# A change to a kernel

A Trainium2 kernel in Tile. Each change is traced through the code before it is run; then its result is given, and at the end why.

## The inputs

From the reference program:

~~~python
kernel_name = 'mk_decoder_postln_d2_seqx_r4_847a3f'
~~~

The reference program's inputs, by name, type and shape:

~~~text
x: float32 [16, 128, 512]
ctx_512: float32 [16, 128, 128]
L0_attn_wq: float32 [512, 512]
L0_attn_bq: float32 [512]
L0_attn_wk: float32 [128, 512]
L0_attn_bk: float32 [128]
L0_attn_wv: float32 [128, 512]
L0_attn_bv: float32 [128]
L0_attn_wo: float32 [512, 512]
L0_attn_bo: float32 [512]
L0_xattn_Wq: float32 [2048, 512]
L0_xattn_w_kc_q: float32 [16, 128, 384]
L0_xattn_w_kc_kv: float32 [16, 128, 128]
L0_xattn_W_qr: float32 [16, 384, 64]
L0_xattn_W_kr: float32 [16, 128, 64]
L0_xattn_Wo: float32 [512, 2048]
L0_ffn_w1: float32 [1408, 512]
L0_ffn_w2: float32 [1408, 512]
L0_ffn_w3: float32 [512, 1408]
L1_attn_Wqkv: float32 [512, 1536]
L1_attn_bqkv: float32 [1536]
L1_attn_Wout: float32 [512, 512]
L1_attn_bout: float32 [512]
L1_attn_slopes: float32 [16]
L1_xattn_Wq: float32 [512, 512]
L1_xattn_Wkv_expand: float32 [1024, 128]
L1_xattn_Wout: float32 [512, 512]
L1_ffn_gate_weight: float32 [8, 512]
L1_ffn_gate_up_weights: float32 [8, 704, 512]
L1_ffn_down_weights: float32 [8, 512, 352]
L1_ffn_shared_gate_up: float32 [1408, 512]
L1_ffn_shared_down: float32 [512, 704]
~~~

## The kernel

This version passes the check below. Parts that the changes do not touch are left out, as marked.

~~~python
import math
from contextlib import ExitStack
import numpy as np
import concourse.bass as bass
import concourse.tile as tile
from concourse import mybir
from concourse._compat import with_exitstack
from concourse.bass_types import dram_disjoint_views
from concourse.masks import make_identity
F32 = mybir.dt.float32
F32R = mybir.dt.float32r
AF = mybir.ActivationFunctionType
ALU = mybir.AluOpType
AX = mybir.AxisListType
P = 128
NB = 16
D = 512
KC = D // P
H = 16
HD = 32
KV = 4
DC = 128
R = 64
DCQ = 384
F0 = 1408
NF0 = F0 // P
NP = 8
PW = D * F0 // P // NP
E = 8
FE = 352
NX = E + 2
ECH = (128, 128, 96)
RAW = D + DCQ + 3 * R + DC + D
EW = KC * 2 * FE + 3 * D
NT = 2 * NB + E - 1
NEG = -1.0e30
EPS = 1e-5
@with_exitstack
def decoder_kernel(ctx: ExitStack, tc: tile.TileContext, a: dict, out: bass.AP):
    nc = tc.nc
    const = ctx.enter_context(tc.tile_pool(name="const", bufs=1))
    xp = ctx.enter_context(tc.tile_pool(name="x", bufs=1))
    small = ctx.enter_context(tc.tile_pool(name="small", bufs=6))
    dram = ctx.enter_context(tc.tile_pool(name="dram", bufs=1, space=bass.MemoryType.DRAM))
    class Banks:
        guard = None
        def share(self, **banks):
            self.close()
            self.guard = tc.tile_pool(
                name="psum", bufs=1, space=bass.MemoryType.PSUM, reuse_waits="tile"
            )
            self.pool, self.banks = self.guard.__enter__(), banks
        def close(self):
            if self.guard is not None:
                self.guard.__exit__(None, None, None)
    psum = Banks()
    def bank(tag, shape, name):
        return psum.pool.tile(shape, F32, tag=tag, name=name, bufs=psum.banks[tag])
    psum.share(mm=2, sc=4, pt=2)
    ident = const.tile([P, P], F32, tag="ident", name="ident")
    make_identity(nc, ident)
    nhalf = const.tile([P, 1], F32, tag="nhalf", name="nhalf")
    nc.gpsimd.memset(nhalf, -0.5)
    ones = const.tile([P, P], F32, tag="ones", name="ones")
    nc.gpsimd.memset(ones, 1.0)
    def load_const(name, shape, src, pool=const):
        t = pool.tile(shape, F32, tag=name, name=name)
        nc.sync.dma_start(t, src)
        return t
    x = [xp.tile([P, D], F32, tag=f"x{b}", name=f"x{b}") for b in range(NB)]
    def load_x(b0, b1):
        for b in range(b0, b1):
            nc.sync.dma_start(x[b], a["x"][b])
    def bc(t, n):
        return t.unsqueeze(1).broadcast_to([t.shape[0], n, t.shape[1]])
    def bc4(t, n):
        return t.unsqueeze(1).broadcast_to([t.shape[0], n, t.shape[1], t.shape[2]])
    def spread(t, n):
        return t.unsqueeze(2).broadcast_to([t.shape[0], t.shape[1], n])
    def statistics(b, engine=nc.gpsimd):
        st = small.tile([P, 6], F32, tag="st", name="st")
        nc.vector.bn_stats(st, x[b])
        mv = small.tile([P, 2], F32, tag="mv", name="mv")
        nc.vector.bn_aggr(mv, st)
        ve = small.tile([P, 1], F32, tag="ve", name="ve")
        engine.tensor_scalar(ve, mv[:, 1:2], EPS, None, ALU.add)
        rstd = small.tile([P, 1], F32, tag="rstd", name="rstd")
        nc.gpsimd.tensor_tensor(rstd, ve, nhalf, ALU.pow)
        return mv[:, 0:1], rstd
    def layernorm(b):
        mean, rstd = statistics(b)
        nc.vector.tensor_scalar(x[b], x[b], mean, rstd, ALU.subtract, ALU.mult)
    def transpose_x(xT, b, at):
        tr = bank("mm", [P, KC, P], "tr")
        for k in range(KC):
            nc.tensor.transpose(tr[:, k, :], x[b][:, k * P : (k + 1) * P], ident)
        nc.scalar.copy(xT[:, :, at : at + P], tr)
    def chain(tasks, name, pairs, then):
        got = {}
        def one(n, lhsT, rhs):
            if n == 0:
                got["p"] = bank("mm", [P, D], name)
            nc.tensor.matmul(got["p"], lhsT=lhsT, rhs=rhs, start=(n == 0), stop=(n == len(pairs) - 1))
            if n == len(pairs) - 1:
                then(got["p"])
        for n, (lhsT, rhs) in enumerate(pairs):
            tasks.append((0.86, lambda n=n, lhsT=lhsT, rhs=rhs: one(n, lhsT, rhs)))
    def project_out(oT, wo, b):
        po = bank("mm", [P, D], "po")
        for c in range(KC):
            nc.tensor.matmul(po, lhsT=oT[:, c, :], rhs=wo[:, c, :], start=(c == 0), stop=(c == KC - 1))
        nc.vector.tensor_tensor(x[b], x[b], po, ALU.add)
        layernorm(b)
    class Pipeline:
        def __init__(self, lags):
            self.lags, self.items, self.n = lags, [], 0
        def step(self):
            for stage, lag in sorted(enumerate(self.lags), key=lambda s: s[1]):
                i = self.n - lag
                if 0 <= i < len(self.items):
                    self.items[i][stage]()
            self.n += 1
        def push(self, stages):
            self.items.append(stages)
            self.step()
        def drain(self):
            for _ in range(max(self.lags)):
                self.step()
    class Softmax:
        def __init__(self, pool, sc, mask, p=None):
            self.pool, self.sc, self.mask, self.p = pool, sc, mask, p
        def start(self):
            src = self.sc
            if self.mask is not None:
                src = self.pool.tile([P, 4, P], F32, tag="t", name="t", bufs=3)
                nc.vector.tensor_tensor(src, self.sc, bc(self.mask, 4), ALU.add)
            nmx = small.tile([P, 4], F32, tag="nmx", name="nmx")
            nc.vector.tensor_reduce(nmx, src, axis=AX.X, op=ALU.max, negate=True)
            self.sm = small.tile([P, 4], F32, tag="sm", name="sm")
            if self.p is None:
                self.p = self.pool.tile([P, 4, P], F32, tag="p", name="p", bufs=5)
# ... lines 142 to 145 left out
        def finish(self):
            rs = small.tile([P, 4], F32, tag="rs", name="rs")
            nc.vector.reciprocal(rs, self.sm)
            nc.gpsimd.tensor_tensor(self.p, self.p, spread(rs, P), ALU.mult)
        def turn(self):
            pt = bank("pt", [P, 4, P], "pt")
            for j in range(4):
                nc.tensor.transpose(pt[:, j, :], self.p[:, j, :], ident)
            self.pT = self.pool.tile([P, 4, P], F32, tag="pT", name="pT", bufs=5)
            nc.vector.tensor_copy(self.pT, pt)
    class Share:
        def __init__(self, tasks, parts):
            self.tasks, self.parts, self.part, self.at, self.spent = tasks, parts, 0, 0, 0.0
            self.cost = sum(c for c, _ in tasks)
        def deal(self):
            self.part += 1
            upto = self.cost * self.part / self.parts
            while self.at < len(self.tasks) and (self.spent < upto - 0.5 or self.part >= self.parts):
                cost, run = self.tasks[self.at]
                run()
                self.spent += cost
                self.at += 1
        def rest(self):
            self.parts = self.part
            self.deal()
    def attend(pool, mask, wo, prepare, score, value):
        held = {}
        share = Share(prepare(0), 1)
        share.deal()
        late = []
        for n in range(NB + 2):
# ... lines 177 to 183 left out
            if n >= 2:
                av = bank("pt", [P, KC, P], "av")
                value(av, n - 2, [s.pT for s in held.pop(n - 2)])
                oT = pool.tile([P, KC, P], F32, tag="oT", name="oT", bufs=2)
# ... lines 188 to 200 left out
    GB = 4
    TG = GB * P
    NG = NB // GB
    p2w = tc.tile_pool(name="p2w", bufs=1, side="right")
    p2w_ = p2w.__enter__()
    wqr = p2w_.tile([P, KC, H * R], F32, tag="wqr", name="wqr")
    mT = [p2w_.tile([P, D], F32, tag=f"mT{h}", name=f"mT{h}") for h in range(H)]
    wkr = p2w_.tile([P, H * R], F32, tag="wkr", name="wkr")
    def fold(pool, i, raw, take):
        ch = pool.tile([P, 2, R], F32, tag="ch", name="ch", bufs=2)
        def inner():
            pc = bank("mm", [P, 2, R], "pc")
            for j in range(2):
                for q in range(3):
                    nc.tensor.matmul(
                        pc[:, j, :], lhsT=raw[:, j, D + q * P : D + (q + 1) * P],
                        rhs=raw[:, j, D + DCQ + q * R : D + DCQ + (q + 1) * R], start=(q == 0), stop=(q == 2),
                    )
            nc.vector.tensor_copy(ch, pc)
        def behind(j):
            o = D + DCQ + 3 * R
            pm = bank("mm", [P, D], "pm")
            nc.tensor.matmul(pm, lhsT=raw[:, j, o : o + DC], rhs=raw[:, j, o + DC : o + DC + D], start=True, stop=True)
            take(mT[2 * i + j], pm)
        def outer():
            pg = bank("mm", [P, KC, 2, R], "pg")
            for k in range(KC):
                for j in range(2):
                    nc.tensor.matmul(
                        pg[:, k, j, :], lhsT=raw[:, j, k * P : (k + 1) * P], rhs=ch[:, j, :], start=True, stop=True
                    )
            nc.vector.tensor_copy(wqr[:, :, i * P : (i + 1) * P], pg.rearrange("p k j r -> p k (j r)"))
        return [(1.4, inner), (0.86, lambda: behind(0)), (0.86, lambda: behind(1)), (1.9, outer)]
    with tc.tile_pool(name="p1", bufs=1) as p1:
        wr = p1.tile([P, KC, 640], F32, tag="wr", name="wr")
        wv = p1.tile([P, KC, P], F32, tag="wv", name="wv")
        cols = p1.tile([P, 4, 5], F32, tag="cols", name="cols")
        bv = p1.tile([P, P], F32, tag="bv", name="bv")
        bo = p1.tile([P, D], F32, tag="bo", name="bo")
        wo = p1.tile([P, KC, D], F32, tag="wo", name="wo")
        br = p1.tile([P, 5], F32, tag="br", name="br")
        b2 = p1.tile([P, 5], F32, tag="b2", name="b2")
        with tc.tile_pool(name="p1a", bufs=1, side="right") as p1a:
            rsn = p1a.tile([P, 640], F32, tag="rsn", name="rsn")
            nc.sync.dma_start(rsn, a["rope_s"].partition_broadcast(P))
            rc = p1a.tile([P, 640], F32, tag="rc", name="rc")
            nc.sync.dma_start(rc, a["rope_c"].partition_broadcast(P))
            w = p1a.tile([P, KC, 640], F32, tag="w", name="w")
# ... lines 249 to 258 left out
            for c in range(5):
                at = slice(c * P, (c + 1) * P)
                t1 = p1a.tile([P, KC, 4, 2, 16], F32, tag="t1", name="t1", bufs=2)
# ... lines 262 to 276 left out
        LATE = H // 2 - 2
# ... lines 278 to 280 left out
        rawp = tc.tile_pool(name="raw", bufs=2, side="right", reuse_waits="tile")
        rawp_ = rawp.__enter__()
        def folds(i0, i1):
            tasks = []
            for i in range(i0, i1):
                raw = rawp_.tile([P, 2, RAW], F32, tag="raw", name=f"raw{i}")
                nc.sync.dma_start(raw, a["l0x_raw"][i].rearrange("p (h n) -> p h n", h=2))
                tasks += fold(p1, i, raw, nc.scalar.copy)
            return tasks
        groups = {}
        def prepare(g):
            if g == NG:
                return folds(2, LATE)
            xT = p1.tile([P, KC, TG], F32, tag="xT", name="xT")
            qkT = p1.tile([P, 5, TG], F32, tag="qkT", name="qkT", bufs=2)
            v = p1.tile([P, GB, P], F32, tag="v", name="v", bufs=2)
            groups[g] = qkT, v
            tasks = []
            def turn(i):
                transpose_x(xT, g * GB + i, i * P)
                nc.gpsimd.tensor_tensor(x[g * GB + i], x[g * GB + i], bo, ALU.add)
# ... lines 302 to 308 left out
            def values_in(i):
                if i == 0:
                    got["pv"] = bank("mm", [P, GB, P], "pv")
                for k in range(KC):
                    nc.tensor.matmul(
                        got["pv"][:, i, :], lhsT=xT[:, k, i * P : (i + 1) * P], rhs=wv[:, k, :],
                        start=(k == 0), stop=(k == KC - 1),
                    )
                if i == GB - 1:
                    nc.vector.tensor_tensor(v, got["pv"], bc(bv, GB), ALU.add)
            tasks += [(0.93, lambda i=i: values_in(i)) for i in range(GB)]
            return tasks + (folds(g - 2, g - 1) if g >= 2 else [])
        def score(sc, n):
            qkT = groups[n // GB][0]
            toks = slice(n % GB * P, (n % GB + 1) * P)
            for j in range(4):
                for c in range(KV):
                    rows = slice(c * HD, (c + 1) * HD)
                    nc.tensor.matmul(sc[c][:, j, :], lhsT=qkT[rows, j, toks], rhs=qkT[rows, 4, toks], start=True, stop=True)
        def value(av, n, pT):
            v = groups[n // GB][1]
            for c in range(KV):
                rows = slice(c * HD, (c + 1) * HD)
                nc.tensor.matmul(av[rows], lhsT=v[:, n % GB, rows], rhs=pT[c], start=True, stop=True)
        attend(p1, mask1, wo, prepare, score, value)
        rawp.__exit__(None, None, None)
    pre_pool = tc.tile_pool(name="pre", bufs=2, reuse_waits="tile")
    pre = pre_pool.__enter__()
    class Ternary:
        def __init__(self, pool):
            self.pool, self.w, self.part, self.th = pool, {}, {}, {}
        def load(self, n, q, pool):
            raw = pool.tile([P, PW], F32, tag="piece", name="piece", bufs=2)
            nc.sync.dma_start(raw, a[f"l0f_w{n + 1}"][:, q * PW : (q + 1) * PW])
            return raw
        def add(self, n, q):
            raw = self.load(n, q, self.pool)
            if q == 0:
                self.part[n] = self.pool.tile([P, NP], F32, tag="part", name="part", bufs=2)
# ... lines 348 to 350 left out
            if q == NP - 1:
                one = small.tile([P, 1], F32, tag="one", name="one")
# ... lines 353 to 355 left out
                th = const.tile([P, 2], F32, tag=f"th{n}", name=f"th{n}")
                mean = small.tile([P, 1], F32, tag="mean", name="mean")
# ... lines 358 to 361 left out
        def cut(self, n, q, pool):
            raw = self.load(n, q, pool)
            if q == 0:
                home = pre if n < 2 else pool
                self.w[n] = home.tile([P, F0 * KC], F32R, tag="pre" if n < 2 else "w3", name=f"ffn_w{n}")
            out = self.w[n][:, q * PW : (q + 1) * PW]
            nc.vector.tensor_scalar(out, raw, self.th[n][:, 1:2], None, ALU.is_lt)
            nc.vector.scalar_tensor_tensor(out, raw, self.th[n][:, 0:1], out, ALU.is_gt, ALU.subtract)
    with tc.tile_pool(name="p2", bufs=1, reuse_waits="tile") as p2:
        psum.share(mm=2, sc=2, av=4)
# ... lines 372 to 374 left out
        Q = P // 4
        dkv = dram.tile([NB, P, DC], F32, tag="dkv", name="dkv")
        hd = DC // 2
        def rotate(g):
            blocks = slice(g * GB, (g + 1) * GB)
            ct = p2.tile([P, GB, DC], F32, tag="ct", name="ct")
            nc.sync.dma_start(ct, a["ctx"][blocks].rearrange("b l d -> l b d"))
            kvr = p2.tile([P, GB, DC], F32, tag="kvr", name="kvr")
            t2 = p2.tile([P, GB, DC], F32, tag="t2", name="t2")
            nc.gpsimd.tensor_tensor(t2[:, :, 0:hd], ct[:, :, hd:DC], bc(s2[:, 0:hd], GB), ALU.mult)
            nc.gpsimd.tensor_tensor(t2[:, :, hd:DC], ct[:, :, 0:hd], bc(s2[:, hd:DC], GB), ALU.mult)
            nc.gpsimd.tensor_tensor(kvr, ct, bc(c2, GB), ALU.mult)
            nc.gpsimd.tensor_tensor(kvr, kvr, t2, ALU.add)
            nc.sync.dma_start(dkv[blocks].rearrange("b l d -> l b d"), kvr)
            return kvr
        def context(g, kvr):
            reps = []
            for i in range(GB):
                rep = p2.tile([P, 4, DC], F32, tag="rep", name="rep", bufs=GB + 1)
# ... lines 394 to 401 left out
            kvT = p2.tile([P, TG], F32, tag="kvT", name="kvT")
            nc.scalar.copy(kvT, pk.rearrange("p b l -> p (b l)"))
            xT = p2.tile([P, KC, TG], F32, tag="xT", name="xT")
# ... lines 405 to 407 left out
        def project(xT, kvT, half):
            qT = p2.tile([P, 4, TG], F32, tag="qT", name="qT")
            kT = p2.tile([P, 4, TG], F32, tag="kT", name="kT")
# ... lines 411 to 420 left out
        class Heads:
            def __init__(self, b, half, qT, kT, rep):
# ... lines 423 to 431 left out
                p = p2.tile([P, 2, 4, P], F32, tag="p", name="p", bufs=2)
                self.turned = p2.tile([P, 8, 4, Q], F32, tag="pT", name="pT", bufs=2)
# ... lines 434 to 437 left out
            def turn(self):
                p = self.p
                for par, s in enumerate(self.soft):
                    s.finish()
                    nc.vector.transpose(
                        self.turned[:, 4 * par : 4 * par + 4].rearrange("p h k q -> p (h k q)"),
                        p[:, par].rearrange("p h k -> p (h k)"),
                    )
            def values(self):
                av = [bank("av", [P, 8, Q], "av") for _ in range(4)]
                for kj in range(4):
                    for qi in range(4):
                        rows = slice(qi * Q, (qi + 1) * Q)
                        nc.tensor.matmul(
                            av[qi], lhsT=self.rep[rows, kj, :], rhs=self.turned[rows, :, kj, :],
                            start=(kj == 0), stop=(kj == 3),
                        )
                self.cc = p2.tile([P, 8, P], F32, tag="cc", name="cc", bufs=2)
                for qi in range(4):
                    nc.scalar.copy(self.cc[:, :, qi * Q : (qi + 1) * Q], av[qi])
# ... lines 458 to 472 left out
        for i in range(LATE, H // 2):
            raw = pre.tile([P, 2, RAW], F32, tag="pre", name=f"raw{i}")
# ... lines 475 to 503 left out
    psum.share(mm=2, sc=3, pt=2, av=1)
    wq4 = []
    with tc.tile_pool(name="p3", bufs=1) as p3:
        w1, w2 = (tern.w[n].rearrange("p (k f) -> p k f", k=KC) for n in range(2))
        def inputs(g):
            xh = p3.tile([P, KC, TG], F32R, tag="xh", name="xh", bufs=2)
            xl = p3.tile([P, KC, TG], F32R, tag="xl", name="xl", bufs=2)
            def one(i):
                at = slice(i * P, (i + 1) * P)
                tr = bank("mm", [P, KC, P], "tr")
                for k in range(KC):
                    nc.tensor.transpose(tr[:, k, :], x[g * GB + i][:, k * P : (k + 1) * P], ident)
                nc.scalar.copy(xh[:, :, at], tr)
                nc.vector.tensor_tensor(xl[:, :, at], tr, xh[:, :, at], ALU.subtract)
            return (xh, xl), [lambda i=i: one(i) for i in range(GB)]
        xs, todo = inputs(0)
# ... lines 520 to 524 left out
        for g in range(NG):
# ... lines 526 to 529 left out
            for f in range(NF0):
# ... lines 531 to 541 left out
                sg = p3.tile([P, TG], F32, tag="sg", name="sg", bufs=2)
                nc.scalar.activation(sg, pa, AF.Sigmoid)
                ht = p3.tile([P, TG], F32, tag="ht", name="ht", bufs=2)
                nc.vector.tensor_tensor(ht, sg, pb, ALU.mult)
                hh = p3.tile([P, TG], F32R, tag="hh", name="hh", bufs=NF0 + 1)
                nc.scalar.copy(hh, ht)
                hl = p3.tile([P, TG], F32R, tag="hl", name="hl", bufs=NF0 + 1)
# ... lines 549 to 553 left out
            else:
                for n in range(2):
                    t = pre.tile([P, 2, 3 * D], F32, tag="pre", name=f"wq4{n}")
# ... lines 557 to 569 left out
    p5w = tc.tile_pool(name="p5w", bufs=1, side="right")
    p5w_ = p5w.__enter__()
    with tc.tile_pool(name="p4", bufs=1) as p4:
        diff = load_const("diff", [P, P], a["diff_t"], p5w_)
        maskT = load_const("maskT", [P, P], a["mask_t"], p5w_)
        nsl = p4.tile([P, H], F32, tag="nsl", name="nsl")
        nc.sync.dma_start(nsl, a["l1a_slopes"].partition_broadcast(P))
        nc.vector.tensor_scalar(nsl, nsl, -1.0, None, ALU.mult)
        bcol = p4.tile([P, 8], F32, tag="bcol", name="bcol")
        nc.sync.dma_start(bcol, a["l1a_bcol"])
        bv4 = p4.tile([P, D], F32, tag="bv4", name="bv4")
        nc.sync.dma_start(bv4, a["l1a_bv"].partition_broadcast(P))
        bo4 = p4.tile([P, D], F32, tag="bo4", name="bo4")
        nc.sync.dma_start(bo4, a["l1a_bo"].partition_broadcast(P))
        dec = []
        wo4 = p5w_.tile([P, KC, D], F32, tag="wo4", name="wo4")
        nc.sync.dma_start(wo4, a["l1a_wo"])
        wqo5 = p5w_.tile([P, 2, KC, D], F32, tag="wqo5", name="wqo5")
        nc.sync.dma_start(wqo5, a["l1x_wqo"])
        wkv5 = p5w_.tile([P, 2 * D], F32, tag="wkv5", name="wkv5")
        nc.sync.dma_start(wkv5, a["l1x_wkv"])
        causal = load_const("causal", [P, P], a["causal"], p5w_)
        def load_context(g):
            ct = p5w_.tile([P, GB, DC], F32, tag="ct", name="ct", bufs=2)
            nc.sync.dma_start(ct, a["ctx"][g * GB : (g + 1) * GB].rearrange("b l d -> l b d"))
            return ct
        ct0 = load_context(0)
        psum.share(mm=2, sc=4, av=2)
        pipe = Pipeline((0, 1, 2))
        for g in range(NG):
            xT = p4.tile([P, KC, TG], F32, tag="xT", name="xT", bufs=2)
            for i in range(GB):
                transpose_x(xT, g * GB + i, i * P)
                nc.gpsimd.tensor_tensor(x[g * GB + i], x[g * GB + i], bo4, ALU.add)
            if g == 0:
                for j in range(4):
                    dj = p4.tile([P, 4, P], F32, tag=f"dec{j}", name=f"dec{j}")
                    for c in range(4):
                        h = 4 * c + j
                        nc.scalar.activation(dj[:, c, :], diff, AF.Exp, scale=nsl[:, h : h + 1])
                    nc.gpsimd.tensor_tensor(dj, dj, bc(maskT, 4), ALU.mult)
                    dec.append(dj)
            qkT = p4.tile([P, 8, TG], F32, tag="qkT", name="qkT", bufs=2)
            for c in range(8):
# ... lines 614 to 620 left out
            for i in range(GB):
# ... lines 622 to 627 left out
                v = p4.tile([P, D], F32, tag="v", name="v", bufs=6)
                nc.vector.tensor_tensor(v, pv, bv4, ALU.add)
                vs.append(v)
            for i in range(GB):
                toks = slice(i * P, (i + 1) * P)
                mine = {}
                def scores(qkT=qkT, toks=toks, mine=mine):
                    sc = [bank("sc", [P, 4, P], "sc") for _ in range(4)]
                    for c in range(4):
                        for j in range(4):
                            rows = slice(j * HD, (j + 1) * HD)
                            nc.tensor.matmul(
                                sc[j][:, c, :], lhsT=qkT[rows, 4 + c, toks], rhs=qkT[rows, c, toks],
                                start=True, stop=True,
                            )
                    mine["sT"] = []
                    for j in range(4):
                        sT = p4.tile([P, 4, P], F32, tag="sT", name="sT", bufs=8)
                        nc.vector.tensor_tensor(sT, sc[j], dec[j], ALU.mult)
                        mine["sT"].append(sT)
                def values(v=vs[i], mine=mine):
                    av = bank("av", [P, KC, P], "av")
                    for c in range(4):
                        for j in range(4):
                            h = 4 * c + j
                            nc.tensor.matmul(
                                av[j * HD : (j + 1) * HD, c, :], lhsT=v[:, h * HD : (h + 1) * HD],
                                rhs=mine["sT"][j][:, c, :], start=True, stop=True,
                            )
                    oT = p4.tile([P, KC, P], F32, tag="oT", name="oT", bufs=2)
                    nc.scalar.copy(oT, av)
                    mine["oT"] = oT
                pipe.push((scores, values, lambda mine=mine, b=g * GB + i: project_out(mine["oT"], wo4, b)))
        pipe.drain()
    pre_pool.__exit__(None, None, None)
    moe = ctx.enter_context(tc.tile_pool(name="moe", bufs=1))
    shared = []
    for n in range(2):
        t = moe.tile([P, EW], F32, tag=f"sw{n}", name=f"sw{n}")
        shared.append(t)
    slots_x = dram.tile([NT * P, D], F32, tag="slots_x", name="slots_x")
    slots_y = dram.tile([NT * P, D], F32, tag="slots_y", name="slots_y")
    with tc.tile_pool(name="p5", bufs=1) as p5:
        gate = load_const("gate", [P, KC, E], a["l1f_gate"], moe)
        irev = load_const("irev", [P, E], a["irev"], moe)
        before = moe.tile([P, P], F32, tag="before", name="before")
        nc.vector.tensor_tensor(before, maskT, ident, ALU.subtract)
        count = moe.tile([P, NB + NT + 1], mybir.dt.int32, tag="count", name="count")
        nc.gpsimd.iota(count[:, 0:NB], [[P, NB]], base=0, channel_multiplier=0)
        nc.gpsimd.iota(count[:, NB : NB + NT], [[1, NT]], base=0, channel_multiplier=0)
        nc.gpsimd.iota(count[:, NB + NT :], [[1, 1]], base=0, channel_multiplier=1)
        ramp = moe.tile([P, NB + NT + 1], F32, tag="ramp", name="ramp")
        nc.vector.tensor_copy(ramp, count)
        wq5, wo5 = wqo5[:, 0], wqo5[:, 1]
        psum.share(mm=2, sc=4, pt=2)
        groups = {}
        def prepare(g):
            if g == NG:
                return []
            ct = load_context(g) if g else ct0
            if g == 0:
                for n in range(2):
                    nc.sync.dma_start(shared[n], a["l1f_w"][E + n])
                zero = p5.tile([P, D], F32, tag="zero", name="zero")
                nc.gpsimd.memset(zero, 0.0)
                nc.sync.dma_start(
                    slots_x.rearrange("(n p) d -> p n d", p=P), zero.unsqueeze(1).broadcast_to([P, NT, D])
                )
            ctT = p5.tile([P, TG], F32, tag="ctT", name="ctT", bufs=2)
            xT = p5.tile([P, KC, TG], F32, tag="xT", name="xT", bufs=2)
            qT = p5.tile([P, KC, TG], F32, tag="qT", name="qT", bufs=2)
            kT = p5.tile([P, KC, TG], F32, tag="kT", name="kT", bufs=2)
            vs = [p5.tile([P, D], F32, tag="v", name="v", bufs=2 * GB) for _ in range(GB)]
            groups[g] = qT, kT, vs
            def turn_context():
                pk = bank("mm", [P, GB, P], "pk")
                for i in range(GB):
                    nc.tensor.transpose(pk[:, i, :], ct[:, i, :], ident)
                nc.scalar.copy(ctT, pk.rearrange("p b l -> p (b l)"))
            tasks = [(0.64, turn_context)]
            tasks += [(0.64, lambda i=i: transpose_x(xT, g * GB + i, i * P)) for i in range(GB)]
            for c in range(KC):
                cols = slice(c * P, (c + 1) * P)
                chain(
                    tasks, "pk2", [(wkv5[:, cols], ctT)], lambda pk2, c=c: nc.vector.tensor_copy(kT[:, c, :], pk2)
                )
                chain(
                    tasks, "pq", [(wq5[:, k, cols], xT[:, k, :]) for k in range(KC)],
                    lambda pq, c=c: nc.scalar.mul(qT[:, c, :], pq, 1.0 / math.sqrt(HD)),
                )
            for i in range(GB):
                chain(
                    tasks, "pv", [(ctT[:, i * P : (i + 1) * P], wkv5[:, D : 2 * D])],
                    lambda pv, i=i: nc.scalar.copy(vs[i], pv),
                )
            return tasks
        def score(sc, n):
            qT, kT, _ = groups[n // GB]
            toks = slice(n % GB * P, (n % GB + 1) * P)
            for c in range(4):
                for j in range(4):
                    rows = slice(j * HD, (j + 1) * HD)
                    nc.tensor.matmul(sc[j][:, c, :], lhsT=qT[rows, c, toks], rhs=kT[rows, c, toks], start=True, stop=True)
        def value(av, n, pT):
            v = groups[n // GB][2][n % GB]
            for c in range(4):
                for j in range(4):
                    h = 4 * c + j
                    nc.tensor.matmul(
                        av[j * HD : (j + 1) * HD, c, :], lhsT=v[:, h * HD : (h + 1) * HD], rhs=pT[j][:, c, :],
                        start=True, stop=True,
                    )
        attend(p5, causal, wo5, prepare, score, value)
    psum.share(mm=2, sc=3, pt=2, av=1)
    p5w.__exit__(None, None, None)
    GU = KC * 2 * FE
    with tc.tile_pool(name="p6", bufs=1, reuse_waits="tile") as p6:
        acts = {}
        w12 = []
        slots = []
        which = p6.tile([P, NT], mybir.dt.int32, tag="which", name="which")
        def gate_up(w):
            return w[:, 0:GU].rearrange("p (k f) -> p k f", k=KC)
        def down_w(w):
            return w[:, GU:].rearrange("p (m d) -> p m d", d=D)
        xTs = []
        for g in range(0, NG, 2):
            pair = p6.tile([P, 2, KC, TG], F32, tag="ew", name=f"xT{g}", bufs=3)
            xTs += [pair[:, 0], pair[:, 1]]
        with tc.tile_pool(name="p6a", bufs=1, side="right", reuse_waits="tile") as p6a:
# ... lines 758 to 762 left out
                for i in range(GB):
                    for k in range(KC):
                        nc.tensor.matmul(
                            pl[:, g * GB + i, :], lhsT=xT[:, k, i * P : (i + 1) * P], rhs=gate[:, k, :],
                            start=(k == 0), stop=(k == KC - 1),
                        )
            def gt(name, shape=(P, NB, E)):
                return p6a.tile(list(shape), F32, tag=name, name=name)
            lg, sc, top, eq = (gt(n) for n in ("lg", "gsc", "top", "eq"))
            m = gt("gm", (P, NB))
            nc.vector.tensor_reduce(m, pl, axis=AX.X, op=ALU.max)
            nc.vector.tensor_tensor(lg, pl, spread(m, E), ALU.subtract)
            nc.scalar.activation(sc, lg, AF.Exp)
            nc.vector.tensor_reduce(m, sc, axis=AX.X, op=ALU.add)
            nc.vector.reciprocal(m, m)
            nc.vector.tensor_tensor(sc, sc, spread(m, E), ALU.mult)
            chosen = []
            for n in range(2):
                src = (sc, top)[n]
                wn = p6.tile([P, NB], F32, tag=f"w{n}", name=f"w{n}")
                oh = gt(f"oh{n}")
                nc.vector.tensor_reduce(wn, src, axis=AX.X, op=ALU.max)
                nc.vector.tensor_tensor(eq, src, spread(wn, E), ALU.is_equal)
                nc.vector.tensor_tensor(eq, eq, bc(irev, NB), ALU.mult)
                nc.vector.tensor_reduce(m, eq, axis=AX.X, op=ALU.max)
                nc.vector.tensor_tensor(oh, eq, spread(m, E), ALU.is_equal)
                if n == 0:
                    nc.vector.scalar_tensor_tensor(top, oh, -2.0, sc, ALU.mult, ALU.add)
                w12.append(wn)
                chosen.append(oh)
            both = gt("both")
            nc.vector.tensor_tensor(both, chosen[0], chosen[1], ALU.add)
            def hidden(n, g):
                gu = gate_up(shared[n])
                act = p6.tile([P, 3, TG], F32, tag=f"act{n}{g}", name=f"act{n}{g}")
                for m_, mw in enumerate(ECH):
                    f0 = m_ * P
                    pg = bank("sc", [P, TG], "pg")
                    pu = bank("pt", [P, TG], "pu")
                    for dst, off in ((pg, f0), (pu, FE + f0)):
                        for k in range(KC):
                            nc.tensor.matmul(
                                dst[:mw], lhsT=gu[:, k, off : off + mw], rhs=xTs[g][:, k, :],
                                start=(k == 0), stop=(k == KC - 1),
                            )
                    sg = p6.tile([P, TG], F32, tag="sg", name="sg", bufs=3)
                    nc.scalar.activation(sg[:mw], pg[:mw], AF.Silu)
                    nc.vector.tensor_tensor(act[:mw, m_, :], sg[:mw], pu[:mw], ALU.mult)
                acts[n, g] = act
            hidden(0, 0)
# ... lines 813 to 815 left out
            nc.tensor.matmul(rank[:, 1].rearrange("p b e -> p (b e)"), lhsT=ones, rhs=flat, start=True, stop=True)
            place = gt("place", (P, NB + 1, E))
            nc.vector.memset(place[:, 0, :], 0.0)
            for b in range(NB):
                nc.vector.tensor_tensor(place[:, b + 1, :], place[:, b, :], rank[:, 1, b, :], ALU.add)
            full = gt("full", (P, E, NB))
            nc.vector.tensor_tensor(full, spread(place[:, NB, :], NB), bc(ramp[:, 0:NB], E), ALU.is_gt)
            first = gt("first", (P, E + 1))
            nc.vector.memset(first, 0.0)
            nc.vector.tensor_reduce(first[:, 1:], full, axis=AX.X, op=ALU.add)
            for e in range(1, E):
                nc.vector.tensor_tensor(first[:, e + 1 : e + 2], first[:, e + 1 : e + 2], first[:, e : e + 1], ALU.add)
            past = gt("past", (P, NT, E - 1))
            tiles = ramp[:, NB : NB + NT]
            nc.vector.tensor_tensor(past, spread(tiles, E - 1), bc(first[:, 1:E], NT), ALU.is_ge)
            expert = gt("expert", (P, NT))
            nc.vector.tensor_reduce(expert, past, axis=AX.X, op=ALU.add)
            nc.vector.tensor_scalar(which, expert, float(P), ramp[:, NB + NT : NB + NT + 1], ALU.mult, ALU.add)
            nc.vector.scalar_tensor_tensor(
                place[:, 0:NB, :], bc(first[:, 0:E], NB), float(P), place[:, 0:NB, :], ALU.mult, ALU.add
            )
            nc.vector.tensor_tensor(place[:, 0:NB, :], place[:, 0:NB, :], rank[:, 0], ALU.add)
            for n in range(2):
                nc.vector.tensor_tensor(eq, chosen[n], place[:, 0:NB, :], ALU.mult)
                nc.vector.tensor_reduce(m, eq, axis=AX.X, op=ALU.add)
                sl = p6.tile([P, NB], mybir.dt.int32, tag=f"slot{n}", name=f"slot{n}")
                nc.vector.tensor_copy(sl, m)
                slots.append(sl)
            views = dram_disjoint_views(slots_x, 2 * NB)
            for b in range(NB):
                for n in range(2):
                    nc.gpsimd.indirect_dma_start(
                        out=views[2 * b + n], out_offset=bass.IndirectOffsetOnAxis(ap=slots[n][:, b : b + 1], axis=0),
                        in_=x[b], in_offset=None,
                    )
        table = a["l1f_w"].rearrange("n p f -> (n p) f")
        with tc.tile_pool(name="p6r", bufs=1, side="right", reuse_waits="tile") as p6r:
            class Tile:
                def __init__(self, t):
                    self.t = t
                    self.w = p6.tile([P, EW], F32, tag="ew", name=f"ew{t}", bufs=3)
                    nc.gpsimd.indirect_dma_start(
                        out=self.w, out_offset=None, in_=table,
                        in_offset=bass.IndirectOffsetOnAxis(ap=which[:, t : t + 1], axis=0),
                    )
                    self.x = p6r.tile([P, D], F32, tag="xs", name="xs", bufs=3)
                    nc.sync.dma_start(self.x, slots_x[t * P : (t + 1) * P, :])
                def turn(self):
                    tr = bank("mm", [P, KC, P], "tr")
                    for k in range(KC):
                        nc.tensor.transpose(tr[:, k, :], self.x[:, k * P : (k + 1) * P], ident)
                    self.xT = p6r.tile([P, KC, P], F32, tag="xsT", name="xsT", bufs=2)
                    nc.scalar.copy(self.xT, tr)
                def up(self):
                    gu = gate_up(self.w)
                    pg = bank("sc", [P, FE], "rg")
                    pu = bank("sc", [P, FE], "ru")
                    for dst, off in ((pg, 0), (pu, FE)):
                        for k in range(KC):
                            nc.tensor.matmul(
                                dst, lhsT=self.xT[:, k, :], rhs=gu[:, k, off : off + FE],
                                start=(k == 0), stop=(k == KC - 1),
                            )
                    sg = p6.tile([P, FE], F32, tag="sg", name="rsg", bufs=3)
                    nc.scalar.activation(sg, pg, AF.Silu)
                    self.act = p6r.tile([P, FE], F32, tag="ract", name="ract", bufs=2)
                    nc.vector.tensor_tensor(self.act, sg, pu, ALU.mult)
                def turn_act(self):
                    tr = bank("pt", [P, 3, P], "rt")
                    for m_, mw in enumerate(ECH):
                        nc.tensor.transpose(tr[:mw, m_, :], self.act[:, m_ * P : m_ * P + mw], ident)
                    self.actT = p6r.tile([P, 3, P], F32, tag="ractT", name="ractT", bufs=2)
                    nc.vector.tensor_copy(self.actT[:, 0:2, :], tr[:, 0:2, :])
                    nc.vector.tensor_copy(self.actT[: ECH[2], 2, :], tr[: ECH[2], 2, :])
                def down(self):
                    dn = down_w(self.w)
                    po = bank("av", [P, D], "ry")
                    for m_, mw in enumerate(ECH):
                        nc.tensor.matmul(
                            po, lhsT=self.actT[:mw, m_, :], rhs=dn[:mw, m_, :], start=(m_ == 0), stop=(m_ == 2)
                        )
                    y = p6.tile([P, D], F32, tag="y", name="ry", bufs=6)
                    nc.vector.tensor_copy(y, po)
                    nc.sync.dma_start(slots_y[self.t * P : (self.t + 1) * P, :], y)
            def shared_down(tasks, b):
                g, i = divmod(b, GB)
                chain(
                    tasks, "po", [
                        (acts[n, g][:mw, m_, i * P : (i + 1) * P], down_w(shared[n])[:mw, m_, :])
                        for n in range(2) for m_, mw in enumerate(ECH)
                    ],
                    lambda po: nc.vector.tensor_tensor(x[b], x[b], po, ALU.add),
                )
            ahead = {0: Tile(0)}
            for g in range(NG):
                for n in range(2):
                    if (n, g) != (0, 0):
                        hidden(n, g)
                if g % 2:
                    ahead[len(ahead)] = Tile(len(ahead))
            EARLY = 7
            tasks = []
            for b in range(EARLY):
                shared_down(tasks, b)
            share = Share(tasks, NT)
            for step in range(NT + 2):
                if step < NT:
                    ahead[step].turn()
                if 0 <= step - 2:
                    ahead[step - 2].turn_act()
                if 0 <= step - 1 < NT:
                    ahead[step - 1].up()
                if 0 <= step - 2:
                    ahead.pop(step - 2).down()
                if 3 <= step + 2 < NT:
                    ahead[step + 2] = Tile(step + 2)
                if step < NT:
                    share.deal()
            def normalize(b, stats):
                mean, rstd = stats
                shift = small.tile([P, 1], F32, tag="shift", name="shift")
                nc.vector.tensor_scalar(shift, mean, rstd, -1.0, ALU.mult, ALU.mult)
                nc.scalar.activation(x[b], x[b], AF.Identity, bias=shift, scale=rstd)
                nc.sync.dma_start(out[b], x[b])
            norms = []
            for b in range(NB):
                if EARLY + b < NB:
                    tasks = []
                    shared_down(tasks, EARLY + b)
                    Share(tasks, 1).deal()
                for n in range(2):
                    y = p6.tile([P, D], F32, tag="y", name="yb", bufs=6)
                    nc.gpsimd.indirect_dma_start(
                        out=y, out_offset=None, in_=slots_y,
                        in_offset=bass.IndirectOffsetOnAxis(ap=slots[n][:, b : b + 1], axis=0),
                    )
                    nc.vector.scalar_tensor_tensor(x[b], y, w12[n][:, b : b + 1], x[b], ALU.mult, ALU.add)
                norms.append((b, statistics(b, nc.vector)))
                if b:
                    normalize(*norms.pop(0))
            normalize(*norms.pop(0))
    psum.close()
def _chunks(w):
    return w.reshape(-1, P, w.shape[1]).transpose(1, 0, 2)
def _constants():
    f = np.float32
    inv = f(1.0) / f(10000.0) ** (np.arange(0, HD, 2, dtype=f) / f(HD))
    ang = np.arange(H, dtype=f)[:, None] * inv[None]
    cos = np.concatenate([np.cos(ang), np.cos(ang)], 1)
    sin = np.concatenate([-np.sin(ang), np.sin(ang)], 1)
    def table(t):
        q = t.reshape(KV, KV, HD).transpose(1, 0, 2).reshape(-1) * f(HD**-0.5)
        return np.concatenate([q, t[:KV].reshape(-1)]).astype(f)
    inv2 = f(1.0) / f(10000.0) ** (np.arange(0, DC, 2, dtype=f) / f(DC))
    ang2 = np.arange(P, dtype=f)[:, None] * inv2[None]
    s2 = np.repeat(np.sin(ang2), 2, axis=1)
    s2[:, : DC // 2] *= -1
    i = np.arange(P)
    return {
        "rope_c": table(cos),
        "rope_s": table(sin),
        "rope2_c": np.repeat(np.cos(ang2), 2, axis=1).astype(f),
        "rope2_s": s2.astype(f),
        "mask_add": (i[None] <= i[:, None]).astype(f),
        "causal": np.where(i[None] <= i[:, None], f(0), f(NEG)).astype(f),
        "diff_t": np.maximum(i[None] - i[:, None], 0).astype(f),
        "mask_t": (i[None] >= i[:, None]).astype(f),
        "irev": np.tile(np.arange(E, 0, -1), (P, 1)).astype(f),
    }
def _layout(i):
    k = _constants()
    def by_group(t):
        return t.reshape(*t.shape[:-1], KV, KV, HD).swapaxes(-3, -2).reshape(t.shape)
    def halves(t):
        return t.reshape(-1, 2, HD // 2)[:, ::-1].reshape(-1)
    wqkv = np.concatenate([by_group(i["L0_attn_wq"].T), i["L0_attn_wk"].T, i["L0_attn_wv"].T], 1)
    bqk = np.concatenate([by_group(i["L0_attn_bq"]), i["L0_attn_bk"]])
# ... lines 993 to 996 left out
    for h in range(H):
        at = slice(h * P, (h + 1) * P)
        heads.append(np.concatenate([
            i["L0_xattn_Wq"][at],
            _chunks(kcq[h].T).reshape(P, -1),
            _chunks(wqr[h]).reshape(P, -1),
            kckv[h],
            i["L0_xattn_Wo"][:, at].T,
        ], 1))
    raw = np.stack([np.concatenate(heads[2 * n : 2 * n + 2], 1) for n in range(H // 2)])
    gu, dn, sgu, sdn = (
        i["L1_ffn_gate_up_weights"], i["L1_ffn_down_weights"], i["L1_ffn_shared_gate_up"], i["L1_ffn_shared_down"],
    )
    parts = [(gu[e], dn[e]) for e in range(E)]
    for s in range(2):
        at = slice(s * FE, (s + 1) * FE)
        parts.append((np.concatenate([sgu[: 2 * FE][at], sgu[2 * FE :][at]], 0), sdn[:, at]))
    ew = []
    for g, d in parts:
        rows = np.zeros((3 * P, D), np.float32)
        rows[:FE] = d.T
        ew.append(np.concatenate([_chunks(g.T).reshape(P, -1), _chunks(rows).reshape(P, -1)], 1))
    bqkv = i["L1_attn_bqkv"]
    out = {
# ... lines 1021 to 1040 left out
        "l1f_gate": _chunks(i["L1_ffn_gate_weight"].T),
        "l1f_w": np.stack(ew),
        **k,
    }
    return {n: np.ascontiguousarray(v) for n, v in out.items()}
def kernel(**inputs):
# ... lines 1047 to 1051 left out
    for name, v in laid.items():
        arrays[f"in_{name}_dram"] = v
        args[name] = nc.dram_tensor(f"in_{name}_dram", v.shape, mybir.dt.from_np(v.dtype), kind="ExternalInput").ap()
    out = nc.dram_tensor("out_0_dram", (NB, P, D), F32, kind="ExternalOutput").ap()
# ... lines 1056 to 1060 left out
~~~

## The check

Each version is built for the chip and then run in the instruction-level simulator with its race detector on. The run must end, and the outputs must be finite and agree with the reference within bounds. A version can fail by a data race, a semaphore race, a deadlock, NaN or inf, wrong values, a read of memory that it has not written, or a refusal by the build. The simulator fills memory that was never written with NaN and refuses most reads of bytes that still belong to an earlier tile. Tile gives a tile its slot at its first write; tiles of one tag take their slots in the order in which the code first writes them, while other ready work may be reordered; a deadlock over slots is found when the kernel is built. The race detector takes semaphore waits and drains, with what follows from them, as order. Queue order serves between TensorE's matmuls and transposes, except in the row-tile case below; on another engine it does not order a compute instruction's write after an earlier compute instruction's read, whatever the distance. It also counts as data races, when nothing orders them, two engines on one PSUM bank and 32-partition quadrant, reads included; two matmuls from different row tiles of one tiling mode into one bank and quadrant; and two Pool instructions in which different Q7 cores both read or both write the same 16 partitions, the cores being counted from each operand's start partition. A wait on an engine's compute instruction covers its earlier compute instructions. Most reads of SBUF or PSUM bytes last written under another tensor's name are refused, padding included.

## Change 1, to the kernel above

~~~diff
--- before.py
+++ after.py
@@ -67,7 +67,8 @@
         t = pool.tile(shape, F32, tag=name, name=name)
         nc.sync.dma_start(t, src)
         return t
-    x = [xp.tile([P, D], F32, tag=f"x{b}", name=f"x{b}") for b in range(NB)]
+    xw = [xp.tile([P, D + 4], F32, tag=f"x{b}", name=f"x{b}") for b in range(NB)]
+    x = [t[:, 2 : D + 2] for t in xw]
     def load_x(b0, b1):
         for b in range(b0, b1):
             nc.sync.dma_start(x[b], a["x"][b])
@@ -665,18 +666,21 @@
     for n in range(2):
         t = moe.tile([P, EW], F32, tag=f"sw{n}", name=f"sw{n}")
         shared.append(t)
-    slots_x = dram.tile([NT * P, D], F32, tag="slots_x", name="slots_x")
-    slots_y = dram.tile([NT * P, D], F32, tag="slots_y", name="slots_y")
+    slots_x = dram.tile([NT * P, D + 4], F32, tag="slots_x", name="slots_x")
+    choices = dram.tile([(2 * NB + NT) * P, D], F32, tag="choices", name="choices")
     with tc.tile_pool(name="p5", bufs=1) as p5:
         gate = load_const("gate", [P, KC, E], a["l1f_gate"], moe)
         irev = load_const("irev", [P, E], a["irev"], moe)
         before = moe.tile([P, P], F32, tag="before", name="before")
         nc.vector.tensor_tensor(before, maskT, ident, ALU.subtract)
-        count = moe.tile([P, NB + NT + 1], mybir.dt.int32, tag="count", name="count")
+        NC = NB + NT + 1
+        count = moe.tile([P, NC + NB + NT], mybir.dt.int32, tag="count", name="count")
         nc.gpsimd.iota(count[:, 0:NB], [[P, NB]], base=0, channel_multiplier=0)
         nc.gpsimd.iota(count[:, NB : NB + NT], [[1, NT]], base=0, channel_multiplier=0)
-        nc.gpsimd.iota(count[:, NB + NT :], [[1, 1]], base=0, channel_multiplier=1)
-        ramp = moe.tile([P, NB + NT + 1], F32, tag="ramp", name="ramp")
+        nc.gpsimd.iota(count[:, NB + NT : NC], [[1, 1]], base=0, channel_multiplier=1)
+        nc.gpsimd.iota(count[:, NC : NC + NB], [[P, NB]], base=0, channel_multiplier=1)
+        nc.gpsimd.iota(count[:, NC + NB :], [[P, NT]], base=2 * NB * P, channel_multiplier=1)
+        ramp = moe.tile([P, NC + NB + NT], F32, tag="ramp", name="ramp")
         nc.vector.tensor_copy(ramp, count)
         wq5, wo5 = wqo5[:, 0], wqo5[:, 1]
         psum.share(mm=2, sc=4, pt=2)
@@ -688,10 +692,13 @@
             if g == 0:
                 for n in range(2):
                     nc.sync.dma_start(shared[n], a["l1f_w"][E + n])
-                zero = p5.tile([P, D], F32, tag="zero", name="zero")
+                zero = p5.tile([P, D + 4], F32, tag="zero", name="zero")
                 nc.gpsimd.memset(zero, 0.0)
                 nc.sync.dma_start(
-                    slots_x.rearrange("(n p) d -> p n d", p=P), zero.unsqueeze(1).broadcast_to([P, NT, D])
+                    choices.rearrange("(n p) d -> p n d", p=P), zero[:, 0:D].unsqueeze(1).broadcast_to([P, 2 * NB + NT, D])
+                )
+                nc.sync.dma_start(
+                    slots_x.rearrange("(n p) d -> p n d", p=P), zero.unsqueeze(1).broadcast_to([P, NT, D + 4])
                 )
             ctT = p5.tile([P, TG], F32, tag="ctT", name="ctT", bufs=2)
             xT = p5.tile([P, KC, TG], F32, tag="xT", name="xT", bufs=2)
@@ -745,6 +752,7 @@
         acts = {}
         w12 = []
         slots = []
+        infos = []
         which = p6.tile([P, NT], mybir.dt.int32, tag="which", name="which")
         def gate_up(w):
             return w[:, 0:GU].rearrange("p (k f) -> p k f", k=KC)
@@ -766,8 +774,8 @@
                             pl[:, g * GB + i, :], lhsT=xT[:, k, i * P : (i + 1) * P], rhs=gate[:, k, :],
                             start=(k == 0), stop=(k == KC - 1),
                         )
-            def gt(name, shape=(P, NB, E)):
-                return p6a.tile(list(shape), F32, tag=name, name=name)
+            def gt(name, shape=(P, NB, E), dt=F32):
+                return p6a.tile(list(shape), dt, tag=name, name=name)
             lg, sc, top, eq = (gt(n) for n in ("lg", "gsc", "top", "eq"))
             m = gt("gm", (P, NB))
             nc.vector.tensor_reduce(m, pl, axis=AX.X, op=ALU.max)
@@ -838,15 +846,25 @@
             for n in range(2):
                 nc.vector.tensor_tensor(eq, chosen[n], place[:, 0:NB, :], ALU.mult)
                 nc.vector.tensor_reduce(m, eq, axis=AX.X, op=ALU.add)
-                sl = p6.tile([P, NB], mybir.dt.int32, tag=f"slot{n}", name=f"slot{n}")
+                sl = gt(f"slot{n}", (P, NB), mybir.dt.int32)
                 nc.vector.tensor_copy(sl, m)
                 slots.append(sl)
+                info = gt(f"info{n}", (P, NB, 2))
+                nc.vector.tensor_copy(info[:, :, 0], w12[n])
+                nc.vector.scalar_tensor_tensor(
+                    info[:, :, 1], ramp[:, NC : NC + NB], float((n - 2) * NB * P), m, ALU.add, ALU.subtract
+                )
+                infos.append(info)
             views = dram_disjoint_views(slots_x, 2 * NB)
             for b in range(NB):
                 for n in range(2):
+                    at = D + 2 - n * (D + 2)
+                    nc.vector.tensor_copy(xw[b][:, at : at + 2], infos[n][:, b, :])
+                    at = 2 - 2 * n
                     nc.gpsimd.indirect_dma_start(
-                        out=views[2 * b + n], out_offset=bass.IndirectOffsetOnAxis(ap=slots[n][:, b : b + 1], axis=0),
-                        in_=x[b], in_offset=None,
+                        out=views[2 * b + n], element_offset=at,
+                        out_offset=bass.IndirectOffsetOnAxis(ap=slots[n][:, b : b + 1], axis=0),
+                        in_=xw[b][:, at : at + D + 2], in_offset=None,
                     )
         table = a["l1f_w"].rearrange("n p f -> (n p) f")
         with tc.tile_pool(name="p6r", bufs=1, side="right", reuse_waits="tile") as p6r:
@@ -858,12 +876,18 @@
                         out=self.w, out_offset=None, in_=table,
                         in_offset=bass.IndirectOffsetOnAxis(ap=which[:, t : t + 1], axis=0),
                     )
-                    self.x = p6r.tile([P, D], F32, tag="xs", name="xs", bufs=3)
+                    self.x = p6r.tile([P, D + 4], F32, tag="xs", name="xs", bufs=3)
                     nc.sync.dma_start(self.x, slots_x[t * P : (t + 1) * P, :])
                 def turn(self):
                     tr = bank("mm", [P, KC, P], "tr")
                     for k in range(KC):
-                        nc.tensor.transpose(tr[:, k, :], self.x[:, k * P : (k + 1) * P], ident)
+                        nc.tensor.transpose(tr[:, k, :], self.x[:, 2 + k * P : 2 + (k + 1) * P], ident)
+                    info = p6r.tile([P, 2], F32, tag="tell", name="tell", bufs=3)
+                    nc.vector.tensor_tensor(info, self.x[:, 0:2], self.x[:, D + 2 : D + 4], ALU.add)
+                    self.weight = info[:, 0:1]
+                    self.place = p6r.tile([P, 1], mybir.dt.int32, tag="place", name="place", bufs=3)
+                    own = NC + NB + self.t
+                    nc.vector.tensor_tensor(self.place, info[:, 1:2], ramp[:, own : own + 1], ALU.add)
                     self.xT = p6r.tile([P, KC, P], F32, tag="xsT", name="xsT", bufs=2)
                     nc.scalar.copy(self.xT, tr)
                 def up(self):
@@ -894,9 +918,12 @@
                         nc.tensor.matmul(
                             po, lhsT=self.actT[:mw, m_, :], rhs=dn[:mw, m_, :], start=(m_ == 0), stop=(m_ == 2)
                         )
-                    y = p6.tile([P, D], F32, tag="y", name="ry", bufs=6)
-                    nc.vector.tensor_copy(y, po)
-                    nc.sync.dma_start(slots_y[self.t * P : (self.t + 1) * P, :], y)
+                    y = p6.tile([P, D], F32, tag="y", name="ry", bufs=3)
+                    nc.vector.tensor_scalar(y, po, self.weight, None, ALU.mult)
+                    nc.gpsimd.indirect_dma_start(
+                        out=choices, out_offset=bass.IndirectOffsetOnAxis(ap=self.place, axis=0),
+                        in_=y, in_offset=None, compute_op=ALU.add,
+                    )
             def shared_down(tasks, b):
                 g, i = divmod(b, GB)
                 chain(
@@ -913,7 +940,7 @@
                         hidden(n, g)
                 if g % 2:
                     ahead[len(ahead)] = Tile(len(ahead))
-            EARLY = 7
+            EARLY = 10
             tasks = []
             for b in range(EARLY):
                 shared_down(tasks, b)
@@ -937,19 +964,20 @@
                 nc.vector.tensor_scalar(shift, mean, rstd, -1.0, ALU.mult, ALU.mult)
                 nc.scalar.activation(x[b], x[b], AF.Identity, bias=shift, scale=rstd)
                 nc.sync.dma_start(out[b], x[b])
+            rows = choices[0 : 2 * NB * P].rearrange("(n b p) d -> b p n d", n=2, p=P)
+            tasks = []
+            for b in range(EARLY, NB):
+                shared_down(tasks, b)
+            share = Share(tasks, NB - GB)
             norms = []
             for b in range(NB):
-                if EARLY + b < NB:
-                    tasks = []
-                    shared_down(tasks, EARLY + b)
-                    Share(tasks, 1).deal()
-                for n in range(2):
-                    y = p6.tile([P, D], F32, tag="y", name="yb", bufs=6)
-                    nc.gpsimd.indirect_dma_start(
-                        out=y, out_offset=None, in_=slots_y,
-                        in_offset=bass.IndirectOffsetOnAxis(ap=slots[n][:, b : b + 1], axis=0),
-                    )
-                    nc.vector.scalar_tensor_tensor(x[b], y, w12[n][:, b : b + 1], x[b], ALU.mult, ALU.add)
+                if b % GB == 0:
+                    y = p6.tile([P, GB, 2, D], F32, tag="ew", name=f"yb{b}", bufs=3)
+                nc.sync.dma_start(y[:, b % GB], rows[b])
+                if share.part < share.parts:
+                    share.deal()
+                nc.gpsimd.tensor_tensor(x[b], x[b], y[:, b % GB, 0], ALU.add)
+                nc.vector.tensor_tensor(x[b], x[b], y[:, b % GB, 1], ALU.add)
                 norms.append((b, statistics(b, nc.vector)))
                 if b:
                     normalize(*norms.pop(0))
~~~

### Trace

1. The hunks, in order:
   - x tiles: `xw` is [P, 516] and `x` is columns 2:514.
   - DRAM: `slots_x` becomes [4992, 516]; `slots_y` goes; `choices` is [71*128, 512].
   - `count` and `ramp` grow from 56 to 111 columns, with two more iotas.
   - `zero` widens, and a second DMA zeroes `choices`.
   - Router: `gt` takes a dtype; `slot{n}` moves from p6 to p6a; `info{n}` is new.
   - Scatter: the rows carry two extra columns, with `element_offset`.
   - `Tile`: `xs` widens; tags `tell` and `place` are new (bufs=3); `down` scales and does an accumulating scatter; tag `y` goes from 6 to 3 buffers.
   - `EARLY` goes from 7 to 10.
   - Tail: `yb` uses tag `ew`, loads by plain DMA, deals the remaining shared work in 12 parts, and adds on Pool and then Vector.

2. Are the 516-wide rows fully written before they are read? For n=0, `at = D + 2 - n * (D + 2)` is 514, so columns 514:516 get info0; then `at = 2`, and the source is `xw[b][:, 2:516]`. For n=1 the copy goes to columns 0:2 and the source is 0:514. Both sources consist of x plus a pair just written. The n=1 copy touches 0:2 while the n=0 DMA reads 2:516, which are disjoint bytes. Nothing reads an edge column earlier, since every other printed use goes through `x[b]`.

3. What lands in DRAM? Rows have a pitch of 516. n=0 writes 2:516 and n=1 writes 0:514 of its own row. The unwritten pair is zero from the `slots_x` zeroing DMA, whose source is `zero` at 516 columns. The read in `turn`, `self.x[:, 0:2]` plus `self.x[:, D + 2 : D + 4]`, therefore yields weight and place for either choice, and 0, 0 for an empty slot. The transposes start at `2 + k * P`, and the last ends at 514. The out view is 516 wide and the source 514; `element_offset` is the deliberate argument for that. Whether the builder takes the width mismatch is not shown, and the Trainium skill does not say.

4. Index arithmetic. NC=56; `ramp[56+b]` = 128b+p; `ramp[72+t]` = 4096+128t+p. info column 1 is 128b+p+(n-2)*2048-slot. In tile t, the partition for that slot has slot = 128t+p', so the sum is 128b+p+2048n.
   - n=0, b=0, p=0: -4096+4096 = 0.
   - n=1, b=15, p=127: 4095.
   - Empty slot: 4096+slot, at most 4096+4991 = 9087, which is the last of 9088 rows.
   
   The last `own` is 56+16+38 = 110, inside 111 columns. All values are below 2^24, so fp32 and the int32 write are exact. Real slots map one to one and empty slots have their own rows, so no index repeats within a DMA. The skill's DMA page warns that a repeated index loses an addend; that is not met here.

5. Could accumulating DMAs into `choices` lose data or race? All name the whole tensor `choices`, without disjoint views, so the zeroing DMA, the 39 accumulates and the final row loads overlap in Tile's tracking and are serialised with semaphores. They are also to different rows. They are issued from `nc.gpsimd`, where the DMA page puts accumulation, and the dtype is fp32. Each row gets 0 plus one value. Empty slots multiply a finite product by zero weight.

6. `tell` and `place`, three slots: step s writes number s in `turn(s)`, before `down(s-2)`. Live are s-2, s-1, s; number s-3 was last used at step s-1. Three suffice, for first trips and for s=38.

7. Do `y` with three slots, Pool DMAs and the `ew` slots close a cycle? `Tile(3)` is created at step 1 and needs ew0, released by the matmuls of `down(0)` at step 2. Those need `actT` and the `av` bank, not a Pool instruction later than the load. Generally, load u (step u-2) needs the `down(u-3)` matmuls; these need `av` freed by the scaling of u-4, whose `y` slot needs accumulate u-7, issued at step u-5, ahead of load u. No edge points back to load u, so the Pool queue drains.

8. Operands: `nc.vector.tensor_scalar(y, po, self.weight, None, ALU.mult)` has one PSUM tensor and an SBUF [P,1] scalar, both fp32, on Vector. The strided `info[:, :, 1]` is an in-row step of 2. The final Pool `tensor_tensor` reads SBUF only, all operands from partition 0, so the cores keep their own partitions. Views of x start 8 bytes into the tile, aligned for fp32.

9. Are `slots` and `infos` still needed once p6a closes? The tail no longer reads `slots`; it uses `rows`. p6r opens with `reuse_waits="tile"`, so reuse waits for the scatter DMAs that read the offsets.

10. Tail loads: `rows[b]` is [P, 2, D] at rows 2048n+128b+p, as in step 4. `yb` needs 4*2*512 = 4096 floats within EW = 4*704+1536 = 4352. Four `yb` tiles use three slots: the fourth waits for the adds of blocks 0 to 3. The bytes read in each block are those just loaded under that name.

11. Shared work: blocks 10 to 15 give 36 tasks of 0.86, cost 30.96. At b=10 the eleventh deal aims at 28.38 and runs 33 tasks, so block 10 (first six) was finished long before. At b=11, part 12 runs the rest. Each block's shared add is therefore written before its statistics, and blocks 0 to 9 finish with the 39 deals of the main loop. An open chain holds one `mm` bank and `turn` uses the other, which `scalar.copy` frees.

12. Space. Limit about 212992 bytes.
    - Sum 211008, leaving under 2,000.
    - p4: pre 45056, p5w 34304, p4 94304, x 33280, const and small 4608. Sum 211552, leaving under 1,500.
    - Growth over the passing version is about 1 KiB in p5 and 512 bytes in p4.
    - p6 gains in xs and x but saves 6144 in `y`.
    
    p2's total cannot be formed, because parts of its tile list are left out; it grows by 512 bytes.

13. Weighing: no fault follows from the printed lines. The riskiest new access is the accumulating scatter to `choices`; unique rows by `ramp[:, own : own + 1]`, zeroed first and serialised as one tensor, close it. The residual doubts are the builder's view of 514-wide sources into 516-wide rows and the 512 extra bytes in p2. The forecast is a pass.

Verdict before the run: it passes the check (chance of passing: 82 in 100).

### Result

The version passed the check.

## Why change 1 passed

A near version produced NaN or inf:

~~~text
NonfiniteError: choices_9083 has 131072 nan elements, 100%
~~~

From that version to this one:

~~~diff
--- before.py
+++ after.py
@@ -696,4 +696,7 @@
                 nc.gpsimd.memset(zero, 0.0)
                 nc.sync.dma_start(
+                    choices.rearrange("(n p) d -> p n d", p=P), zero[:, 0:D].unsqueeze(1).broadcast_to([P, 2 * NB + NT, D])
+                )
+                nc.sync.dma_start(
                     slots_x.rearrange("(n p) d -> p n d", p=P), zero.unsqueeze(1).broadcast_to([P, NT, D + 4])
                 )
~~~

`down` no longer stores its rows plainly. It sends them with `compute_op=ALU.add` to `choices`, so each DMA reads its destination and adds to it. `choices` is a new DRAM tile, and nothing but the added DMA in `prepare` puts a value there first. That DMA spreads `zero[:, 0:D]` over all `2 * NB + NT` = 71 blocks of 128 rows, the blocks for empty slots included. It covers the same tensor as the accumulates, so Tile orders it before them.

The near version lacks exactly that DMA and still zeroes `slots_x`. Its message, `choices_9083 has 131072 nan elements, 100%`, is the simulator's fill for unwritten memory, which an add cannot remove. 131072 is 128 × 2 × 512, the size of one `rows[b]` load in the tail, so that load is likely where the NaN was reported.

The other half is the index. `info[:, :, 1]` plus `ramp[:, own : own + 1]` gives 128b + p + 2048n for a filled slot and 4096 + slot for an empty one. No row repeats within a DMA and every row that the tail loads receives one value, so the skill's DMA page's rule that a repeated index keeps only one addend is not met. The fill is stated by the check.

On a chip. No chip run of this version is shown, and a pass in the simulator leaves that open.

The trace in hindsight. Step 5 decided it, with the row arithmetic of step 4: "Each row gets 0 plus one value" is what the near run breaks. Two statements in step 5 are false as written. "Each row" is too wide: the 4992 slots reach 4992 of the 9088 rows, and the other 4096, which the tail never loads, keep only the 0. The other is "All name the whole tensor". The tail loads `rows[b]` name 256 of the 9088 rows. The ordering still follows, because each accumulate has `out=choices` and overlaps them.

The space sums of step 12 recount to 211008 and 211552 bytes, partly on left-out lines; its p2 total was left open. The pass settles that doubt and the one in steps 3 and 13 about 514-wide sources going into 516-wide rows, as far as the build and simulator go.

To carry over. When plain stores become accumulating DMAs into a new DRAM tile, check that an ordered write sets every row that is later accumulated into or read, and that the row indices within each DMA are unique.
